# A change to a kernel

A Trainium2 kernel in raw Bass. Each change is traced through the code before it is run; then its result is given, and at the end why.

## The inputs

From the reference program:

~~~python
kernel_name = 'mk_adaln_ffn_d1_seqx_r8_489a11'
~~~

The reference program's inputs, by name, type and shape:

~~~text
x: float32 [8, 128, 256]
cond_2048: float32 [8, 256]
L0_cond_ada_w: float32 [256, 1536]
L0_cond_ada_b: float32 [1536]
L0_cond_qkv_w: float32 [256, 6144]
L0_cond_qkv_b: float32 [6144]
L0_cond_out_w: float32 [2048, 256]
L0_cond_out_b: float32 [256]
L0_cond_ffn_w1: float32 [256, 1024]
L0_cond_ffn_b1: float32 [1024]
L0_cond_ffn_w2: float32 [1024, 256]
L0_cond_ffn_b2: float32 [256]
L0_ffn_W_fc: float32 [1024, 256]
L0_ffn_W_proj: float32 [256, 1024]
~~~

## The kernel

This version passes the check below. Parts that the changes do not touch are left out, as marked.

~~~python
from contextlib import ExitStack
import concourse.bass as bass
from concourse import mybir
F32 = mybir.dt.float32
F32R = mybir.dt.float32r
BF16 = mybir.dt.bfloat16
ALU = mybir.AluOpType
ACT = mybir.ActivationFunctionType
AX = mybir.AxisListType
P = 128
B = 8
D = 256
KD = D // P
H = 16
HG = 4
NG = H // HG
SQ = 4
NQ = B // SQ
TQ = SQ * P
HID = 1024
NC = HID // P
UG = NQ * HG
NU = NG * UG
GROUP = 64
SCALE = float(P) ** -0.5
# ... lines 26 to 29 left out
SHIFT1, SCALE1, GATE1, SHIFT2, SCALE2, GATE2 = (KD * n for n in range(6))
NA = 6 * KD
QB, KB, VB = NA, NA + H, NA + 2 * H
# ... lines 33 to 35 left out
NBIAS = F2B + KD
BQ, BK, BV, BS, BO, BY = 0, 1, 2, 3, 4, 6
def adaln_block(nc, x, cond, ada_w, ada_b, qkv_w, qkv_b, out_w, out_b, ffn_w1, ffn_b1, ffn_w2, ffn_b2,
                w_fc, w_proj, out):
    ctx = ExitStack()
    with ctx:
        def sb(name, shape, dt=F32):
            return ctx.enter_context(nc.sbuf_tensor(name, shape, dt))
        def sem(name):
            return ctx.enter_context(nc.semaphore(name))
        xt = sb("xt", [P, B, D])
        xr = sb("xr", [P, B, D])
        yT = sb("yT", [P, KD, B * P])
# ... lines 49 to 64 left out
        xc = nc.alloc_sbuf_tensor_at("xc", [P, 4, TQ], F32, offset=w1_lo_at)
# ... lines 66 to 75 left out
        k1T = nc.alloc_sbuf_tensor_at("k1T", [P, HG, TQ], F32, offset=pairs_at + HG * TQ * 4)
# ... lines 77 to 79 left out
        kT = sb("kT", [P, TQ])
        o2_hi = sb("o2_hi", [P, TQ], F32R)
        u3 = sb("u3", [P, TQ])
        o2_lo = sb("o2_lo", [P, TQ], F32R)
        prob = sb("prob", [P, 2, SQ, P])
        probT = sb("probT", [P, SQ, P])
# ... lines 86 to 92 stand in the diff
        PIECE = 2 * D
        NS = 2 * PIECE // GROUP
        t_raw = sb("t_raw", [P, 2, PIECE])
# ... lines 96 to 103 left out
        bias = sb("bias", [P, NBIAS])
# ... lines 105 to 132 left out
        xc_hi, xc_lo = (t[:, :].rearrange("p (c t) -> p c t", c=4) for t in (w1_hi, w1_lo))
# ... lines 134 to 137 left out
        bank = [ctx.enter_context(nc.psum_tensor(f"bank{n}", [P, TQ], F32)) for n in range(8)]
        cond_in, arow_in, bias_in, ada1_in, ada2_in = (
            sem(n) for n in ("cond_in", "arow_in", "bias_in", "ada1_in", "ada2_in"))
        x_in = [sem(f"x{n}_in") for n in range(NQ)]
        wqk0_in = sem("wqk0_in")
        wqk_in, wv_in, wo_in, tern_in = sem("wqk_in"), sem("wv_in"), sem("wo_in"), sem("tern_in")
        w1_in, w2_in, out_done_dma = sem("w1_in"), sem("w2_in"), sem("out_stored")
        zeroed, ident_set, half_set = sem("zeroed"), sem("ident_set"), sem("half_set")
        small_t, small_cp = sem("small_t"), sem("small_cp")
        ada_mm, ada_ready, ada_sum = sem("ada_mm"), sem("ada_ready"), sem("ada_sum")
        st_done, mv_done, ve_done, rstd_done, xn_done, xt_done = (
            sem(n) for n in ("st_done", "mv_done", "ve_done", "rstd_done", "xn_done", "xt_done"))
        mod_a, mod_d, xs_hi, xs_lo = sem("mod_a"), sem("mod_d"), sem("xs_hi"), sem("xs_lo")
        x01_hi, xn0_done, xt0_done = sem("x01_hi"), sem("xn0_done"), sem("xt0_done")
        wqk_h, wqk_l, wv_h, wv_l, wo_h, wo_l = (
            sem(n) for n in ("wqk_h", "wqk_l", "wv_h", "wv_l", "wo_h", "wo_l"))
        w1_h, w1_l, w2_h, w2_l = (sem(n) for n in ("w1_h", "w1_l", "w2_h", "w2_l"))
        q_mm, k_mm, s_mm, t_mm, v_mm, pv_mm, out_mm = (
            sem(n) for n in ("q_mm", "k_mm", "s_mm", "t_mm", "v_mm", "pv_mm", "out_mm"))
        exp_done, p_done, v_done, o_h, o_l = (sem(n) for n in ("exp_done", "p_done", "v_done", "o_h", "o_l"))
        q0_done, k0_done, q1_done, k1_done = (sem(n) for n in ("q0_done", "k0_done", "q1_done", "k1_done"))
        p1_mm, p2_mm, p3_mm, p4_mm, p5_mm, p6_mm, p7_mm = (sem(f"p{n}_mm") for n in range(1, 8))
# ... lines 160 to 166 stand in the diff
        gated, gt_mm, xr_done, xrt_mm, xrT_done = (
            sem(n) for n in ("gated", "gt_mm", "xr_done", "xrt_mm", "xrT_done"))
        f1_mm, gelu_done, h_h, h_l, f2_mm, f2_gated, x3_done = (
            sem(n) for n in ("f1_mm", "gelu_done", "h_h", "h_l", "f2_mm", "f2_gated", "x3_done"))
        wt_mm, w1T_done, w2T_done = sem("wt_mm"), sem("w1T_done"), sem("w2T_done")
        relu_done, scaled, last_done = sem("relu_done"), sem("scaled"), sem("last_done")
        z_mm, r_done, r_h, r_l, sq_done, sq_sum, sum_mm, y3_mm, fin = (
            sem(n) for n in ("z_mm", "r_done", "r_h", "r_l", "sq_done", "sq_sum", "sum_mm", "y3_mm", "fin"))
        ones_set, root_done, rms_done, eps_set = sem("ones_set"), sem("root_done"), sem("rms_done"), sem("eps_set")
# ... lines 176 to 181 left out
        BE = BO + 1
# ... lines 183 to 185 left out
        WS_AT = {3: 0, 5: 1, 6: 2, 7: 3}
# ... lines 187 to 200 left out
        def pair(G, a):
            return HG * G + a - 2
        def cols(quad, s=None):
            return slice(quad * TQ, (quad + 1) * TQ) if s is None else slice((quad * SQ + s) * P, (quad * SQ + s + 1) * P)
# ... lines 205 to 262 left out
        def _(pool):
# ... lines 264 to 285 left out
            def rstd_of(e):
                s = slice(e * SQ, (e + 1) * SQ)
                pool.wait_ge(mv_done, e + 1)
                nc.gpsimd.tensor_scalar(var_eps[:, s], mv[:, s, 1], LN_EPS, 1.0, ALU.add, ALU.mult).then_inc(ve_done, 1)
                if e == 0:
                    pool.wait_ge(half_set, 1)
                pool.wait_ge(ve_done, e + 1)
                nc.gpsimd.tensor_tensor(rstd[:, s], var_eps[:, s], neg_half[:, :], ALU.pow).then_inc(rstd_done, 1)
            def normalise(i, j):
                pool.wait_ge(rinv_done, i + 1)
                e = prob[:, j % 2, :, :]
                nc.gpsimd.tensor_tensor(e, e, rinv[:, j % 2, :].unsqueeze(2).broadcast_to([P, SQ, P]),
                                        ALU.mult).then_inc(norm_done, 1)
# ... lines 299 to 301 left out
            def ternary_values(G):
                pool.wait_ge(t_q, G + 1)
                dst = t_w[:, G, :] if isinstance(G, int) else t_w[:, bass.ds(G, 1), :].rearrange("p g n -> p (g n)")
# ... lines 305 to 307 left out
            def weight_sums(G, a0, a1, n):
                s = slice(a0 * P, a1 * P)
                nc.gpsimd.tensor_tensor(ws[:, 0, s], raw_qk[:, 2, s], raw_qk[:, 3, s], ALU.add).then_inc(ws_raw, 1)
                nc.gpsimd.tensor_tensor(ws[:, 2, s], raw_qk[:, 0, s], raw_qk[:, 2, s], ALU.subtract).then_inc(ws_raw, 1)
                pool.wait_ge(ws_raw, n + 1)
                nc.gpsimd.tensor_tensor(ws[:, 1, s], ws[:, 0, s], raw_qk[:, 0, s], ALU.subtract).then_inc(ws_raw, 1)
                pool.wait_ge(ws_raw, n + 3)
                nc.gpsimd.tensor_tensor(ws[:, 3, s], raw_qk[:, 1, s], ws[:, 1, s], ALU.subtract).then_inc(ws_raw, 1)
# ... lines 316 to 318 left out
            def unit(G, j, last=False):
# ... lines 320 to 331 left out
                if last:
                    if j in W1_AT:
                        w1_lo_part(W1_AT[j])
# ... lines 335 to 342 stand in the diff
                if j == 2:
# ... lines 344 to 350 stand in the diff
                    wqk_lo_part(WS_AT[j], HG * G + HG + WS_AT[j] + 1)
                if j in WS_AT:
                    ws_lo_part(G + 1, WS_AT[j])
            rstd_of(0)
# ... lines 355 to 381 left out
        def _(act):
# ... lines 383 to 387 left out
            def wqk_hi_part(a, loaded, loads=wqk_in):
                act.wait_ge(loads, loaded)
                hi_part(wqk_hi[:, :, a * P:(a + 1) * P], raw_qk[:, :, a * P:(a + 1) * P], wqk_h)
# ... lines 391 to 393 left out
            def modulate(e, shift, scale, src):
                quad, xf = e % NQ, xfull if e else xq0
                if e:
                    act.wait_ge(xt_done, e)
                act.wait_ge(ada_ready, 1 if e < NQ else 2)
                if e >= 1:
                    act.wait_ge(xs_lo, KD * e)
                for s in range(SQ):
                    b = quad * SQ + s
                    if e == 0:
                        act.wait_ge(xt0_done, s // 2 + 1)
                        src = bank[6:8] if s > 1 else (bank[BV], bank[BO])
                    m = nc.scalar.activation(xf[:, 0, s * P:(s + 1) * P], src[0][:, s * P:(s + 1) * P], ACT.Identity,
                                             bias=ada[:, shift, b:b + 1], scale=ada[:, scale, b:b + 1])
                m.then_inc(mod_a, 1)
                act.wait_ge(mod_a, e + 1)
                hi_part(x_hi[:, 0, cols(quad)], xf[:, 0, :], xs_hi)
                if e:
                    act.wait_ge(mod_d, e + 1)
                    hi_part(x_hi[:, 1, cols(quad)], xfull[:, 1, :], xs_hi)
            def biased_hi(hi, psum, at, ready, count, hi_sem):
                act.wait_ge(ready, count)
                act.nop(nofuse=True)
                nc.scalar.activation(hi, psum, ACT.Identity, bias=bias[:, bass.ds(at, 1)]).then_inc(hi_sem, 1)
            def keep_v(b, count, src=BV):
# ... lines 419 to 426 stand in the diff
                nc.scalar.activation(p1, bank[BQ][:, :], ACT.Copy).then_inc(p1_cp, 1)
            def copy_u2(G, a):
                act.wait_ge(p6_mm, pair(G, a))
# ... lines 430 to 440 stand in the diff
                act.nop(nofuse=True)
                hi_part(ws_hi[:, :, s], ws[:, :, s], ws_h)
# ... lines 443 to 449 stand in the diff
            def o_hi_part(G, j):
                biased_hi(head_output(j)[0][:, :], bank[BO][:, :], HG * G + VB + j % HG, pv_mm, UG * G + j + 1, o_h)
            def before(G, j):
                return (G, j - 1) if j else (G - 1, UG - 1)
            def copy_xrT(quad, src):
# ... lines 455 to 461 left out
            def keep_p(i):
                act.wait_ge(t_mm, i + 1)
                nc.scalar.activation(probT[:, :, :].rearrange("p s t -> p (s t)"), bank[BV][:, :], ACT.Copy).then_inc(p_done, 1)
            def unit(G, j, last=False):
                i = UG * G + j
                pair_unit = j in PAIR_AT and not last
                if last and j >= UG - 2:
                    keep_p(i - 1)
                if j == 4 and not last:
                    for k in range(KD):
# ... lines 472 to 495 stand in the diff
                    pair_k0(*pair_head(G, j))
                if j == 1:
                    wo_hi_part(0, 16 * G + 16)
                if j == 2:
                    wo_hi_part(1, 16 * G + 16)
                    if not last:
                        wqk_hi_part(0, 32 * G + 64)
                    act.wait_ge(tern_in, 32 * NG if last else 32 * G + 32)
                    nc.scalar.activation(t_bf[:, :], t_raw[:, :, :].rearrange("p a b -> p (a b)"), ACT.Copy).then_inc(t_cast, 1)
# ... lines 505 to 512 left out
            nc.scalar.activation(condT[:, :, :], bank[7][:, 0:KD * B].rearrange("p (k b) -> p k b", k=KD), ACT.Copy).then_inc(small_cp, 1)
            act.wait_ge(small_t, 2)
            nc.scalar.activation(bias[:, 0:NA], bank[6][:, 0:NA], ACT.Copy).then_inc(small_cp, 1)
            wqk_hi_part(0, 32, wqk0_in)
            modulate(0, SHIFT1, SCALE1, bank[0:2])
            for k in range(KD):
# ... lines 519 to 540 stand in the diff
            keep_k0(2, 5)
            wo_hi_part(0, 16)
            with act.Fori(0, NG - 1) as G:
                for g, j in group_units(G, range(2, UG + 2)):
# ... lines 545 to 554 stand in the diff
                n = NC * quad + c
                act.wait_ge(f1_mm, n + 1)
                if n >= 2:
                    act.wait_ge(h_l, n - 1)
                nc.scalar.activation(hbuf[:, n % 2, :], bank[n % 2][:, :], ACT.Gelu,
                                     bias=bias[:, F1B + c:F1B + c + 1]).then_inc(gelu_done, 1)
# ... lines 561 to 573 left out
            nc.scalar.activation(ones[:, :], neg_half[:, 0:2], ACT.Copy, scale=-2.0).then_inc(ones_set, 1)
# ... lines 575 to 598 left out
            def ternary_hidden(quad, c, between=None):
# ... lines 600 to 604 left out
                if c:
                    if c > 2 or quad:
                        act.wait_ge(sq_sum, (NC - 1) * quad + max(c - 2, 0))
                    dst = h2[:, c % 2, :]
                else:
                    dst = h2_sum[:, quad, :]
                nc.scalar.activation(dst, hbuf[:, n % 2, :], ACT.Square).then_inc(sq_done, 1)
# ... lines 612 to 628 left out
            nc.scalar.activation(h2[:, 1, 0:D], bank[Y3[B - 1]][:, 0:D], ACT.Copy, scale=rms[:, B - 1:B]).then_inc(scaled, 1)
            act.wait_ge(fin, B - 1)
            act.dma_start(out[B - 2], xr[:, B - 2, :]).then_inc(out_done_dma, 16)
        @block.vector
        def _(dve):
# ... lines 634 to 643 stand in the diff
                    m = nc.vector.bn_aggr(mv[:, e * SQ + s, :], stats[:, e * SQ + s, :])
                m.then_inc(mv_done, 1)
            def normalise(e, src):
                quad = e % NQ
                dve.wait_ge(mv_done, e + 1)
                dve.wait_ge(rstd_done, e + 1)
                if e == 1:
                    dve.wait_ge(xt0_done, SQ // 2)
                if e > 1:
                    dve.wait_ge(xt_done, e - 1)
                if e == NQ:
                    dve.wait_ge(w1_l, 4)
                xn_e = xn2 if e >= NQ else xn1 if e else xn
                for s in range(SQ):
                    n = e * SQ + s
                    m = nc.vector.tensor_scalar(xn_e[:, s, :], src[:, quad * SQ + s, :], mv[:, n, 0:1], rstd[:, n:n + 1],
                                                ALU.subtract, ALU.mult)
                    if e == 0 and s < SQ - 1:
                        m.then_inc(xn0_done, 1)
                m.then_inc(xn_done, 1)
            def modulate(e, shift, scale, src, between=None):
                quad, xf = e % NQ, xfull if e else xq0
                if e:
                    dve.wait_ge(xt_done, e)
                dve.wait_ge(ada_ready, 1 if e < NQ else 2)
                if e:
                    dve.wait_ge(xs_lo, KD * e)
                for s in range(SQ):
                    b = quad * SQ + s
                    if e == 0:
                        dve.wait_ge(xt0_done, s // 2 + 1)
                        src = bank[6:8] if s > 1 else (bank[BV], bank[BO])
                    m = nc.vector.tensor_scalar(xf[:, 1, s * P:(s + 1) * P], src[1][:, s * P:(s + 1) * P],
                                                ada[:, scale + 1, b:b + 1], ada[:, shift + 1, b:b + 1], ALU.mult, ALU.add)
                m.then_inc(mod_d, 1)
                if between:
                    between()
                dve.wait_ge(mod_d, e + 1)
                if e:
                    split_lo(quad, KD * e)
                else:
                    nc.vector.tensor_copy(x_hi[:, 1, cols(quad)], xf[:, 1, :]).then_inc(x01_hi, 1)
                    dve.wait_ge(x01_hi, 1)
                    x_lo_part(quad, 1, xf)
                    dve.wait_ge(xs_hi, 1)
                    x_lo_part(quad, 0, xf)
            def x_lo_part(quad, k, xf=xfull):
                nc.vector.tensor_tensor(x_lo[:, k, cols(quad)], xf[:, k, :], x_hi[:, k, cols(quad)].bitcast(F32),
                                        ALU.subtract).then_inc(xs_lo, 1)
            def split_lo(quad, count):
                for k in range(KD):
                    dve.wait_ge(xs_hi, count + k)
                    x_lo_part(quad, k)
            def plain_lo(lo, psum, hi, ready, count, lo_sem):
                dve.wait_ge(ready, count)
                nc.vector.tensor_tensor(lo, psum, hi.bitcast(F32), ALU.subtract).then_inc(lo_sem, 1)
            def keep_p(i):
                dve.wait_ge(t_mm, i + 1)
                nc.vector.tensor_copy(probT[:, :, :].rearrange("p s t -> p (s t)"), bank[BV][:, :]).then_inc(p_done, 1)
            def biased(dst, src, at, done):
                nc.vector.tensor_scalar(dst, src, bias[:, at:at + 1], None, ALU.add).then_inc(done, 1)
            def keep_q0(a, G, count):
                dve.wait_ge(q_mm, count)
                biased(qT[:, :], bank[BQ][:, :], HG * G + QB + a, q0_done)
            def keep_qk1(a, G, count, q_src, k_src):
# ... lines 709 to 715 stand in the diff
            def pair_q0(G, a):
                dve.wait_ge(p1_cp, pair(G, a))
                dve.wait_ge(p2_mm, pair(G, a))
                joined(qT[:, :], bank[BK][:, :], HG * G + QB + a, p1, q0_done)
# ... lines 720 to 726 stand in the diff
            def x_sums():
                raw = xc
                nc.vector.tensor_tensor(raw[:, 0, :], xfull[:, 0, :], xq0[:, 0, :], ALU.subtract).then_inc(xc_raw, 1)
                nc.vector.tensor_tensor(raw[:, 2, :], xfull[:, 1, :], xfull[:, 0, :], ALU.subtract).then_inc(xc_raw, 1)
                dve.wait_ge(xc_raw, 1)
# ... lines 732 to 743 stand in the diff
                nc.vector.scalar_tensor_tensor(out=lo[:, :], in0=bank[BO][:, :], scalar=bias[:, bass.ds(HG * G + VB + j % HG, 1)],
# ... lines 745 to 750 stand in the diff
                for c in range(KD):
                    y = yT[:, c, cols(quad)]
                    if last:
                        m = nc.vector.scalar_tensor_tensor(out=y, in0=bank[BY + c][:, :], scalar=bias[:, OB + c:OB + c + 1], in1=y,
                                                           op0=ALU.add, op1=ALU.add)
# ... lines 756 to 767 stand in the diff
                if free:
                    dve.wait_ge(t_done, G)
                dve.wait_ge(t_cast, G + 1)
                w = t_bf[:, :].rearrange("p (s c) -> p s c", c=GROUP)
                nc.vector.tensor_reduce(t_sum[:, :], w, axis=AX.X, op=ALU.add, apply_absolute_value=True).then_inc(t_summed, 1)
                dve.wait_ge(t_summed, G + 1)
                nc.vector.tensor_scalar(t_scale[:, :], t_sum[:, :], 1.0 / GROUP, CLIP, ALU.mult, ALU.max).then_inc(t_scaled, 1)
                dve.wait_ge(t_scaled, G + 1)
                nc.vector.tensor_scalar(t_thr[:, :], t_scale[:, :], HALF_UP, None, ALU.mult).then_inc(t_thrd, 1)
            def ternary_compare(G, sign):
                dve.wait_ge(t_thrd, G + 1)
                w = t_bf[:, :].rearrange("p (s c) -> p s c", c=GROUP)
                dst = (t_up if sign > 0 else t_dn)[:, :].rearrange("p (s c) -> p s c", c=GROUP)
                nc.vector.scalar_tensor_tensor(out=dst, in0=w, scalar=float(sign), in1=t_thr[:, :].unsqueeze(2).broadcast_to([P, NS, GROUP]),
                                               op0=ALU.mult, op1=ALU.is_gt).then_inc(t_cmp, 1)
            def add_residual(quad):
                dve.wait_ge(gt_mm, quad + 1)
                for n in range(2):
                    s = slice(quad * SQ + 2 * n, quad * SQ + 2 * n + 2)
                    m = nc.vector.tensor_tensor(xr[:, s, :].rearrange("p s d -> p (s d)"), bank[BO + 1 - n][:, :],
                                                xt[:, s, :].rearrange("p s d -> p (s d)"), ALU.add)
                m.then_inc(xr_done, 1)
            def unit(G, j, last=False):
                i = UG * G + j
                first, second = (isinstance(i, int) and i == n for n in range(2))
                pair_unit = j in PAIR_AT and not last and not first and not second
                end = last and j >= UG - 2
                if not first and not second:
                    o_lo_part(*before(G, j, 2))
# ... lines 797 to 810 stand in the diff
                    pair_q0(*pair_head(G, j))
                dve.wait_ge(exp_done, i + 1)
                nc.vector.reciprocal(rinv[:, j % 2, :], rowsum[:, j % 2, :]).then_inc(rinv_done, 1)
                if pair_unit:
                    pair_k1(*pair_head(G, j))
                if first:
                    keep_q0(1, 0, 2)
                if last and j == 2:
# ... lines 819 to 835 stand in the diff
            stats_of(0, xt)
            normalise(0, xt)
            def ada_part(n, c0, c1, s0, src):
                dve.wait_ge(small_cp, 2)
                dve.wait_ge(ada_mm, 1 + SQ * n)
                nc.vector.tensor_tensor(ada[:, c0:c1, :], src[:, c0 * B:c1 * B].rearrange("p (c b) -> p c b", b=B),
                                        bias[:, c0:c1].unsqueeze(2).broadcast_to([P, c1 - c0, B]), ALU.add).then_inc(ada_sum, 1)
                dve.wait_ge(ada_sum, n + 1)
                nc.vector.tensor_scalar(ada[:, s0:s0 + KD, :], ada[:, s0:s0 + KD, :], 1.0, None, ALU.add).then_inc(ada_ready, 1)
            ada_part(0, 0, GATE1, SCALE1, bank[5])
# ... lines 846 to 852 stand in the diff
            unit(0, 1)
# ... lines 854 to 862 stand in the diff
                    unit(g, j)
            for j in range(2, UG):
                unit(NG - 1, j, last=True)
            o_lo_part(NG - 1, UG - 2)
            modulate(2, SHIFT2, SCALE2, bank[0:2])
            o_lo_part(NG - 1, UG - 1)
# ... lines 869 to 871 left out
            def x3_steps(quad):
                def gate(c):
                    def step():
# ... lines 875 to 877 left out
                        nc.vector.scalar_tensor_tensor(
                            out=xfull[:, c, :].rearrange("p (s t) -> p s t", s=SQ), in0=bank[BY + c][:, :].rearrange("p (s t) -> p s t", s=SQ),
                            scalar=bias[:, F2B + c:F2B + c + 1], in1=seq_scale(GATE2 + c, quad),
                            op0=ALU.add, op1=ALU.mult).then_inc(f2_gated, 1)
                    return step
                def residual(c):
                    def step():
                        dve.wait_ge(f2_gated, KD * quad + c + 1)
                        dve.wait_ge(xrT_done, quad + 1)
                        nc.vector.tensor_tensor(xfull[:, c, :], xfull[:, c, :], yT[:, c, cols(quad)], ALU.add).then_inc(x3_done, 1)
# ... lines 888 to 891 left out
                nc.vector.tensor_copy((w1T, w2T)[n // 2][:, n % 2 * HID:(n % 2 + 1) * HID],
                                      bank[2 + n][:, :].bitcast(BF16)).then_inc((w1T_done, w2T_done)[n // 2], 1)
            for c in range(NC):
# ... lines 895 to 900 stand in the diff
                    dve.wait_ge(xr_done, 2)
                    stats_of(3, xr)
            normalise(3, xr)
            copy_wT(0)
            copy_wT(1)
            modulate(3, SHIFT2, SCALE2, bank[BO:BO + 2])
# ... lines 907 to 987 left out
        def _(pe):
            def split_mm(dst, terms, start=True, stop=True):
                for n, (ah, al, bh, bl) in enumerate(terms):
                    nc.tensor.matmul(dst, ah, bh, start=start and n == 0, stop=False, skip_group_check=True)
                    nc.tensor.matmul(dst, ah, bl, start=False, stop=False, skip_group_check=True)
                    m = nc.tensor.matmul(dst, al, bh, start=False, stop=stop and n == len(terms) - 1, skip_group_check=True)
                return m
# ... lines 995 to 1005 stand in the diff
                wh, wl = ((wqk_hi, wqk_lo), (ws_hi, ws_lo))[w == "sum"]
                if x == "sum":
                    bh, bl = xc_hi[:, c, :], xc_lo[:, c, :]
                else:
                    bh, bl = x_hi[:, c[0], cols(c[1])], x_lo[:, c[0], cols(c[1])]
                return split_mm(bank[dst][:, :], [(wh[:, n, s], wl[:, n, s], bh, bl)], start=start)
            def pair_p1(G, a):
                pe.wait_ge(wqk_l, head(G, a) + 1)
                product(BQ, "raw", 0, a, "raw", (0, 0), start=True).then_inc(p1_mm, 1)
            def pair_p2(G, a):
# ... lines 1016 to 1021 stand in the diff
                pe.wait_ge(q1_done, head(G, a))
                pe.wait_ge(k1_done, head(G, a))
                product(BE, "sum", 0, a, "sum", 0, start=True).then_inc(p5_mm, 1)
            def pair_p7(G, a):
                pe.wait_ge(u2_cp, pair(G, a))
                product(BQ, "sum", 2, a, "sum", 2).then_inc(p7_mm, 1)
            def pair_p4(G, a):
                pe.wait_ge(u3_cp, pair(G, a))
                product(BQ, "raw", 3, a, "sum", 3).then_inc(p4_mm, 1)
            def pair_p3(G, a):
                pe.wait_ge(k1_done, head(G, a) + 1)
                product(BE, "sum", 3, a, "raw", (1, 1)).then_inc(p3_mm, 1)
# ... lines 1034 to 1037 left out
            def scores(G, j):
# ... lines 1039 to 1041 left out
                pe.wait_ge(k1_done if quad else k0_done, head(G, a) + 1)
# ... lines 1043 to 1053 left out
            def pv(G, j):
                a, quad = j % HG, j // HG
                pe.wait_ge(p_done, UG * G + j + 1)
                if isinstance(G, int) and UG * G + j == NU - 2:
                    pe.wait_ge(o_l, NU - 2)
                pe.wait_ge(v_done, UG * G + SQ * (quad + 1))
                for s in range(SQ):
                    b, h = quad * SQ + s, slice(a * P, (a + 1) * P)
                    m = nc.tensor.matmul(bank[BO][:, s * P:(s + 1) * P], vals[:, b, h], probT[:, s, :], start=True, stop=True)
                m.then_inc(pv_mm, 1)
# ... lines 1064 to 1124 left out
            def last_unit(j, extra=None):
# ... lines 1126 to 1130 left out
                if j == 3:
                    v_block(G, 4, BQ)
                    v_block(G, 5, BK)
                if j == 4:
                    pe.wait_ge(q1_done, head(G, 2) + 1)
                    v_block(G, 6, BE)
                if j == 5:
                    pe.wait_ge(v_done, v_count(G, 6))
# ... lines 1139 to 1154 stand in the diff
            pe.wait_ge(ident_set, 1)
            keep_awake(14)
            pe.wait_ge(cond_in, 16)
# ... lines 1158 to 1161 left out
            nc.tensor.transpose(bank[6][:, 0:NA], arow, ident[0:NA, 0:NA]).then_inc(small_t, 1)
# ... lines 1163 to 1169 left out
            def transpose_x(e, dst):
                src = xn2 if e >= NQ else xn1 if e else xn
                if e == 0:
                    for s in range(SQ):
                        if s < SQ - 1:
                            pe.wait_ge(xn0_done, s + 1)
                        else:
                            pe.wait_ge(xn_done, 1)
                        dst = bank[6:8] if s > 1 else (bank[BV], bank[BO])
                        for k in range(KD):
                            m = nc.tensor.transpose(dst[k][:, s * P:(s + 1) * P], src[:, s, k * P:(k + 1) * P], ident[:, :])
                        if s % 2:
                            m.then_inc(xt0_done, 1)
                    return
                pe.wait_ge(xn_done, e + 1)
                for k in range(KD):
                    for s in range(SQ):
                        m = nc.tensor.transpose(dst[k][:, s * P:(s + 1) * P], src[:, s, k * P:(k + 1) * P], ident[:, :])
                m.then_inc(xt_done, 1)
# ... lines 1189 to 1194 left out
            def first_query():
                pe.wait_ge(wqk_l, 1)
                for k, ready in ((1, x01_hi), (0, xs_hi)):
                    pe.wait_ge(ready, 1)
# ... lines 1199 to 1212 left out
                m.then_inc(v_mm, 1)
            first_query()
            pe.wait_ge(bias_in, 64)
# ... lines 1216 to 1222 stand in the diff
            v_block(0, 1, V_FIRST[1])
            v_block(0, 2, V_FIRST[2])
            pe.wait_ge(mod_a, 2)
            pe.wait_ge(mod_d, 2)
            pe.wait_ge(ada2_in, 16)
            ada_product(GATE1, GATE1 + 2, ada_w2, bank[7])
# ... lines 1229 to 1236 left out
            ada_product(GATE1 + 4, GATE1 + 6, ada_w2, bank[7])
            pe.wait_ge(q1_done, 1)
            pe.wait_ge(k1_done, 1)
            qk_products(2, 0, 0)
            ada_product(GATE1 + 6, GATE1 + 8, ada_w2, bank[7])
            pe.wait_ge(q1_done, 2)
# ... lines 1243 to 1249 stand in the diff
            def transpose_y(quad):
                pe.wait_ge(gated, quad + 1)
                for s in range(SQ):
                    for c in range(KD):
                        m = nc.tensor.transpose(bank[BO + 1 - s // 2][:, (s % 2) * D + c * P:(s % 2) * D + (c + 1) * P],
                                                yT[:, c, cols(quad, s)], ident[:, :])
                m.then_inc(gt_mm, 1)
            def transpose_xr(quad, dst):
                pe.wait_ge(xr_done, quad + 1)
                for c in range(KD):
                    for s in range(SQ):
                        m = nc.tensor.transpose(dst[c][:, s * P:(s + 1) * P], xr[:, quad * SQ + s, c * P:(c + 1) * P], ident[:, :])
                m.then_inc(xrt_mm, 1)
            def transpose_y0():
                pe.wait_ge(o_l, NU - 3)
                transpose_y(0)
# ... lines 1266 to 1271 stand in the diff
                    pe.wait_ge(gelu_done, n - 1)
                split_mm(bank[n % 2][:, :],
                         [(w1_hi[:, k * HID + c * P:k * HID + (c + 1) * P], w1_lo[:, k * HID + c * P:k * HID + (c + 1) * P],
                           x_hi[:, k, cols(quad)], x_lo[:, k, cols(quad)]) for k in range(KD)]).then_inc(f1_mm, 1)
# ... lines 1276 to 1288 left out
            def transpose_fc(k):
                dst = bank[2 + k][:, :].bitcast(BF16)
# ... lines 1291 to 1293 left out
            def transpose_proj(half):
                dst = bank[4 + half][:, :].bitcast(BF16)
# ... lines 1296 to 1312 left out
            pe.wait_ge(w1_l, 4)
            for c in range(NC):
                if c:
# ... lines 1316 to 1322 stand in the diff
                    pe.wait_ge(xrT_done, 1)
                    transpose_y(1)
                if c == 6:
                    pe.wait_ge(t_done, NG)
# ... lines 1327 to 1330 left out
            pe.wait_ge(y_acc, NQ * NG + 1)
            ffn2(0, 0)
            pe.wait_ge(xr_done, 2)
# ... lines 1334 to 1428 left out
~~~

## The check

Each version is built for the chip and then run in the instruction-level simulator with its race detector on. The run must end, and the outputs must be finite and agree with the reference within bounds. A version can fail by a data race, a semaphore race, a deadlock, NaN or inf, wrong values, a read of memory that it has not written, or a refusal by the build. The simulator fills memory that was never written with NaN and refuses most reads of bytes that still belong to an earlier tile. The race detector takes semaphore waits and drains, with what follows from them, as order. Queue order serves between TensorE's matmuls and transposes, except in the row-tile case below; on another engine it does not order a compute instruction's write after an earlier compute instruction's read, whatever the distance. It also counts as data races, when nothing orders them, two engines on one PSUM bank and 32-partition quadrant, reads included; two matmuls from different row tiles of one tiling mode into one bank and quadrant; and two Pool instructions in which different Q7 cores both read or both write the same 16 partitions, the cores being counted from each operand's start partition. A wait on an engine's compute instruction covers its earlier compute instructions. Most reads of SBUF or PSUM bytes last written under another tensor's name are refused, padding included.

## Change 1, to the kernel above

~~~diff
--- before.py
+++ after.py
@@ -86,7 +86,7 @@
         o_hi = sb("o_hi", [P, TQ], F32R)
         o_lo = sb("o_lo", [P, TQ], F32R)
         negmax = sb("negmax", [P, 2, SQ])
-        nbias = sb("nbias", [P, 2, SQ])
+        kbias = sb("kbias", [P, H])
         rowsum = sb("rowsum", [P, 2, SQ])
         rinv = sb("rinv", [P, 2, SQ])
         hbuf = sb("hbuf", [P, 2, TQ])
@@ -160,7 +160,7 @@
         p1_cp, u2_cp, u3_cp = sem("p1_cp"), sem("u2_cp"), sem("u3_cp")
         xc_raw, xc_h, xc_l = sem("xc_raw"), sem("xc_h"), sem("xc_l")
         ws_raw, ws_h, ws_l = sem("ws_raw"), sem("ws_h"), sem("ws_l")
-        max_done, nb_done, rinv_done, y_acc = (sem(n) for n in ("max_done", "nb_done", "rinv_done", "y_acc"))
+        max_done, rinv_done, y_acc = (sem(n) for n in ("max_done", "rinv_done", "y_acc"))
         norm_done = sem("norm_done")
         t_cast, t_summed, t_scaled, t_thrd, t_cmp, t_q, t_done = (
             sem(n) for n in ("t_cast", "t_summed", "t_scaled", "t_thrd", "t_cmp", "t_q", "t_done"))
@@ -335,8 +335,9 @@
                     if j == 5:
                         ternary_signs(G)
                     if j == 6:
+                        rstd_of(2)
+                    if j == 7:
                         ternary_values(G)
-                        rstd_of(2)
                     for n in {3: (0,), 4: (1,), 7: (2, 3)}.get(j, ()):
                         w2_lo_part(n)
                     return
@@ -344,7 +345,7 @@
                     wqk_lo_part(0, HG * G + HG + 1)
                     pool.wait_ge(p1_mm, pair(G, 3))
                     weight_sums(G + 1, 0, 3, 8 * G + 4)
-                if j == 5:
+                if j == 4:
                     pool.wait_ge(p3_mm, pair(G, 3))
                     weight_sums(G + 1, 3, 4, 8 * G + 8)
                 if j in (5, 6, 7):
@@ -419,8 +420,12 @@
                 act.wait_ge(v_mm, count)
                 act.nop(nofuse=True)
                 nc.scalar.activation(vals[:, b, :], bank[src][:, :], ACT.Copy).then_inc(v_done, 1)
+            def scaled_k(dst, psum, a, ready, count, done):
+                act.wait_ge(ready, count)
+                act.nop(nofuse=True)
+                nc.scalar.activation(dst, psum, ACT.Identity, bias=kbias[:, bass.ds(a, 1)], scale=SCALE).then_inc(done, 1)
             def keep_k0(a, count):
-                biased_hi(kT[:, :], bank[BK][:, :], (HG * (NG - 1) if a == HG - 1 else 0) + KB + a, k_mm, count, k0_done)
+                scaled_k(kT[:, :], bank[BK][:, :], (HG * (NG - 1) if a == HG - 1 else 0) + a, k_mm, count, k0_done)
             def copy_p1(G, a):
                 act.wait_ge(p1_mm, pair(G, a))
                 act.nop(nofuse=True)
@@ -430,11 +435,9 @@
                 act.nop(nofuse=True)
                 nc.scalar.activation(u2, bank[BQ][:, :], ACT.Copy).then_inc(u2_cp, 1)
             def copy_u3(G, a):
-                act.wait_ge(p7_mm, pair(G, a))
-                act.nop(nofuse=True)
-                nc.scalar.activation(u3[:, :], bank[BQ][:, :], ACT.Copy).then_inc(u3_cp, 1)
+                scaled_k(u3[:, :], bank[BQ][:, :], HG * G + a, p7_mm, pair(G, a), u3_cp)
             def pair_k0(G, a):
-                biased_hi(kT[:, :], bank[BQ][:, :], HG * G + KB + a, p4_mm, pair(G, a), k0_done)
+                scaled_k(kT[:, :], bank[BQ][:, :], HG * G + a, p4_mm, pair(G, a), k0_done)
             def ws_hi_part(G, a):
                 s = slice(a * P, (a + 1) * P)
                 act.wait_ge(ws_raw, 8 * G + (4 if a == HG - 1 else 0))
@@ -443,7 +446,7 @@
             def exps(i, j, seqs):
                 for s in seqs:
                     e = nc.scalar.activation(prob[:, j % 2, s, :], bank[BS][:, s * P:(s + 1) * P], ACT.Exp,
-                                             bias=nbias[:, j % 2, s:s + 1], scale=SCALE,
+                                             bias=negmax[:, j % 2, s:s + 1],
                                              accum_out=rowsum[:, j % 2, s:s + 1])
                 if SQ - 1 in seqs:
                     e.then_inc(exp_done, 1)
@@ -472,24 +475,24 @@
                         wkeep_v(k, 16 * G + 32)
                 if pair_unit:
                     copy_p1(*pair_head(G, j))
-                act.wait_ge(nb_done, i + 1)
+                act.wait_ge(max_done, i + 1)
                 exps(i, j, range(2))
                 if pair_unit:
                     copy_u2(*pair_head(G, j))
                 exps(i, j, range(2, SQ))
                 if last and j == 2:
                     keep_k0(HG - 1, 7)
-                if not last:
-                    if j in (5, 6, 7):
-                        wqk_hi_part(WS_AT[j], 32 * G + 64)
-                    if j in WS_AT:
-                        ws_hi_part(G + 1, WS_AT[j])
                 if pair_unit:
                     copy_u3(*pair_head(G, j))
                 vs = (V_LAST if last else V_AT).get(j, ())
                 for b, src in vs[:2]:
                     keep_v(b, v_count(G, b), src)
                 o_hi_part(*before(G, j))
+                if not last:
+                    if j in (5, 6, 7):
+                        wqk_hi_part(WS_AT[j], 32 * G + 64)
+                    if j in WS_AT:
+                        ws_hi_part(G + 1, WS_AT[j])
                 for b, src in vs[2:]:
                     keep_v(b, v_count(G, b), src)
                 if pair_unit:
@@ -519,22 +522,23 @@
                 wkeep_v(k, 16)
             act.wait_ge(small_t, 3)
             nc.scalar.activation(bias[:, NA:NBIAS], bank[4][:, 0:NBIAS - NA], ACT.Copy).then_inc(small_cp, 1)
-            act.wait_ge(small_cp, 3)
+            nc.scalar.activation(kbias[:, :], bank[4][:, KB - NA:VB - NA], ACT.Copy, scale=SCALE).then_inc(small_cp, 1)
+            act.wait_ge(small_cp, 4)
             wqk_hi_part(1, 32)
             keep_k0(0, 1)
             wqk_hi_part(2, 32)
             keep_v(0, 1)
-            act.wait_ge(nb_done, 1)
+            act.wait_ge(max_done, 1)
             exps(0, 0, range(SQ))
             keep_k0(1, 2)
             wqk_hi_part(3, 32)
             modulate(1, SHIFT1, SCALE1, bank[6:8])
             for b in range(1, SQ):
                 keep_v(b, b + 1, V_FIRST[b])
-            act.wait_ge(nb_done, 2)
+            act.wait_ge(max_done, 2)
             exps(1, 1, range(SQ))
             for n in range(2):
-                act.wait_ge(xc_raw, 4)
+                act.wait_ge(xc_raw, 3 + n)
                 hi_part(xc_hi[:, 2 * n:2 * n + 2, :], xc[:, 2 * n:2 * n + 2, :], xc_h)
             ws_hi_part(0, 3)
             o_hi_part(0, 0)
@@ -545,10 +549,10 @@
                     unit(g, j)
             for j in range(2, UG):
                 unit(NG - 1, j, last=True)
-            modulate(2, SHIFT2, SCALE2, bank[0:2])
-            keep_p(NU - 1)
             act.wait_ge(half_set, 1)
             nc.scalar.activation(scratch[:, :], neg_half[:, :], ACT.Gelu)
+            keep_p(NU - 1)
+            modulate(2, SHIFT2, SCALE2, bank[0:2])
             o_hi_part(NG - 1, UG - 1)
             w2_hi_part(3)
             def ffn1_gelu(quad, c):
@@ -634,10 +638,12 @@
             nc.vector.memset(yT[:, :, :], 0.0).then_inc(y_acc, 1)
             dve.wait_ge(ident_set, 1)
             nc.vector.tensor_copy(ident_bf[:, :], ident[:, :]).then_inc(ident_set, 1)
-            def stats_of(e, src):
+            def stats_of(e, src, seqs=range(SQ)):
                 quad = e % NQ
-                for s in range(SQ):
+                for s in seqs:
                     m = nc.vector.bn_stats(stats[:, e * SQ + s, :], src[:, quad * SQ + s, :])
+                if SQ - 1 not in seqs:
+                    return
                 m.then_inc(st_done, 1)
                 dve.wait_ge(st_done, e + 1)
                 for s in range(SQ):
@@ -709,7 +715,8 @@
                 dve.wait_ge(q_mm, count)
                 biased(q1T[:, a, :], bank[q_src][:, :], HG * G + QB + a, q1_done)
                 dve.wait_ge(k_mm, count)
-                biased(k1T[:, a, :], bank[k_src][:, :], HG * G + KB + a, k1_done)
+                nc.vector.tensor_scalar(k1T[:, a, :], bank[k_src][:, :], SCALE, kbias[:, HG * G + a:HG * G + a + 1],
+                                        ALU.mult, ALU.add).then_inc(k1_done, 1)
             def joined(dst, src, at, part, done):
                 nc.vector.scalar_tensor_tensor(out=dst, in0=src, scalar=bias[:, bass.ds(at, 1)], in1=part,
                                                op0=ALU.add, op1=ALU.add).then_inc(done, 1)
@@ -720,7 +727,8 @@
             def pair_k1(G, a):
                 dve.wait_ge(u3_cp, pair(G, a))
                 dve.wait_ge(p5_mm, pair(G, a))
-                joined(k1T[:, a, :], bank[BE][:, :], HG * G + KB + a, u3[:, :], k1_done)
+                nc.vector.scalar_tensor_tensor(out=k1T[:, a, :], in0=bank[BE][:, :], scalar=SCALE, in1=u3[:, :],
+                                               op0=ALU.mult, op1=ALU.add).then_inc(k1_done, 1)
             def pair_q1(G, a):
                 dve.wait_ge(p3_mm, pair(G, a))
                 joined(q1T[:, a, :], bank[BE][:, :], HG * G + QB + a, u2, q1_done)
@@ -732,12 +740,12 @@
                 nc.vector.tensor_tensor(raw[:, 1, :], xfull[:, 1, :], raw[:, 0, :], ALU.subtract).then_inc(xc_raw, 1)
                 dve.wait_ge(xc_raw, 3)
                 nc.vector.tensor_tensor(raw[:, 3, :], xq0[:, 1, :], raw[:, 1, :], ALU.subtract).then_inc(xc_raw, 1)
-            def x_sums_lo():
-                for n in range(2):
-                    c = slice(2 * n, 2 * n + 2)
-                    dve.wait_ge(xc_h, n + 1)
-                    nc.vector.tensor_tensor(xc_lo[:, c, :], xc[:, c, :], xc_hi[:, c, :].bitcast(F32),
-                                            ALU.subtract).then_inc(xc_l, 1)
+            def x_sums_lo(n):
+                c = slice(2 * n, 2 * n + 2)
+                dve.wait_ge(xc_raw, 4)
+                dve.wait_ge(xc_h, n + 1)
+                nc.vector.tensor_tensor(xc_lo[:, c, :], xc[:, c, :], xc_hi[:, c, :].bitcast(F32),
+                                        ALU.subtract).then_inc(xc_l, 1)
             def o_lo_part(G, j):
                 hi, lo = head_output(j)
                 dve.wait_ge(o_h, UG * G + j + 1)
@@ -745,6 +753,12 @@
                                                in1=hi[:, :].bitcast(F32), op0=ALU.add, op1=ALU.subtract).then_inc(o_l, 1)
             def before(G, j, n):
                 return (G, j - n) if j >= n else (G - 1, UG + j - n)
+            def gate_y(quad):
+                dve.wait_ge(y_acc, NQ * NG + quad)
+                for c in range(KD):
+                    y = yT[:, c, cols(quad)].rearrange("p (s t) -> p s t", s=SQ)
+                    m = nc.vector.tensor_tensor(y, y, seq_scale(GATE1 + c, quad), ALU.mult)
+                m.then_inc(gated, 1)
             def accumulate(i, G, quad, last=False):
                 dve.wait_ge(out_mm, i + 1)
                 dve.wait_ge(y_acc, NQ * G + quad + 1)
@@ -756,12 +770,6 @@
                     else:
                         m = nc.vector.tensor_tensor(y, bank[BY + c][:, :], y, ALU.add)
                 m.then_inc(y_acc, 1)
-                if last:
-                    dve.wait_ge(y_acc, NQ * G + quad + 2)
-                    for c in range(KD):
-                        y = yT[:, c, cols(quad)].rearrange("p (s t) -> p s t", s=SQ)
-                        m = nc.vector.tensor_tensor(y, y, seq_scale(GATE1 + c, quad), ALU.mult)
-                    m.then_inc(gated, 1)
             def seq_scale(chunk, quad):
                 return ada[:, chunk, quad * SQ:(quad + 1) * SQ].unsqueeze(2).broadcast_to([P, SQ, P])
             def ternary_scale(G, free=False):
@@ -797,14 +805,14 @@
                 dve.wait_ge(s_mm, i + 1)
                 nc.vector.tensor_reduce(negmax[:, j % 2, :], bank[BS][:, :].rearrange("p (s t) -> p s t", s=SQ),
                                         axis=AX.X, op=ALU.max, negate=True).then_inc(max_done, 1)
-                dve.wait_ge(max_done, i + 1)
-                nc.vector.tensor_scalar(nbias[:, j % 2, :], negmax[:, j % 2, :], SCALE, None, ALU.mult).then_inc(nb_done, 1)
                 if not first and not end:
                     keep_p(i - 1)
                 if last and j == UG - 2:
-                    add_residual(0)
+                    gate_y(0)
                 if last and j == UG - 1:
-                    normalise(2, xr)
+                    stats_of(2, xr, range(2, SQ))
+                if last and j == 3:
+                    ternary_scale(G, free=True)
                 if first:
                     normalise(1, xt)
                 if pair_unit:
@@ -819,17 +827,21 @@
                     keep_q0(HG - 1, NG - 1, 7)
                 if last and j == UG - 2:
                     keep_qk1(HG - 1, NG - 1, 8, BQ, BK)
+                    add_residual(0)
+                    dve.wait_ge(xr_done, 1)
+                    stats_of(2, xr, range(2))
+                if last and j == UG - 1:
+                    normalise(2, xr)
                 if j == 5:
                     accumulate(i - 2, G, 0, last)
                 if j == 1 and not second:
                     accumulate(i - 2, G - 1, 1)
-                if last and j == UG - 2:
-                    dve.wait_ge(xr_done, 1)
-                    stats_of(2, xr)
+                if j == 3 and not last:
+                    ternary_scale(G)
                 if j == 3:
-                    ternary_scale(G, free=last)
-                if j in (3, 4):
-                    ternary_compare(G, 1 if j == 3 else -1)
+                    ternary_compare(G, 1)
+                if j == (3 if last else 4):
+                    ternary_compare(G, -1)
                 if pair_unit:
                     pair_q1(*pair_head(G, j))
             dve.wait_ge(x_in[0], 16)
@@ -846,7 +858,7 @@
             modulate(0, SHIFT1, SCALE1, bank[0:2])
             dve.wait_ge(x_in[1], 16)
             stats_of(1, xt)
-            dve.wait_ge(small_cp, 3)
+            dve.wait_ge(small_cp, 4)
             keep_q0(0, 0, 1)
             unit(0, 0)
             modulate(1, SHIFT1, SCALE1, bank[6:8])
@@ -854,9 +866,10 @@
             keep_qk1(0, 0, 3, BQ, BK)
             x_sums()
             keep_qk1(1, 0, 4, BE, BY)
+            x_sums_lo(0)
             keep_q0(2, 0, 5)
+            x_sums_lo(1)
             ada_part(1, GATE1, NA, SCALE2, bank[7])
-            x_sums_lo()
             keep_qk1(2, 0, 6, BE, BY)
             with dve.Fori(0, NG - 1) as G:
                 for g, j in group_units(G, range(2, UG + 2)):
@@ -895,6 +908,7 @@
                 h_lo_part(0, c)
                 if c == 1:
                     accumulate(NU - 1, NG - 1, 1, last=True)
+                    gate_y(1)
                 if c == 4:
                     add_residual(1)
                 if c == 5:
@@ -995,11 +1009,9 @@
             def project(dst, qk, a, quad):
                 return split_mm(dst[:, :], [(wqk_hi[:, qk * KD + k, a * P:(a + 1) * P], wqk_lo[:, qk * KD + k, a * P:(a + 1) * P],
                                              x_hi[:, k, cols(quad)], x_lo[:, k, cols(quad)]) for k in range(KD)])
-            def qk_products(a, G, quad, banks=(BQ, BK), between=None):
+            def qk_products(a, G, quad, banks=(BQ, BK)):
                 pe.wait_ge(wqk_l, HG * G + a + 1)
                 project(bank[banks[0]], 0, a, quad).then_inc(q_mm, 1)
-                if between:
-                    between()
                 project(bank[banks[1]], 1, a, quad).then_inc(k_mm, 1)
             def product(dst, w, n, a, x, c, start=False):
                 s = slice(a * P, (a + 1) * P)
@@ -1016,6 +1028,7 @@
                 product(BK, "raw", 1, a, "raw", (1, 0), start=True).then_inc(p2_mm, 1)
             def pair_p6(G, a):
                 pe.wait_ge(ws_l, pair(G, a))
+                pe.wait_ge(xc_l, 2)
                 pe.wait_ge(p1_cp, pair(G, a))
                 product(BQ, "sum", 1, a, "sum", 1).then_inc(p6_mm, 1)
             def pair_p5(G, a):
@@ -1139,16 +1152,17 @@
                     v_block(G, 7, BE)
                 if j == UG - 2:
                     pe.wait_ge(v_done, v_count(G, 5))
-                    qk_products(HG - 1, G, 1, between=extra)
+                    qk_products(HG - 1, G, 1)
+                    extra()
                 out_product(*before(G, j, 2))
                 if j == UG - 2:
                     pe.wait_ge(xr_done, 1)
                 pv(*before(G, j, 1))
                 if j == UG - 1:
-                    transpose_x(2, bank[0:2])
                     pe.wait_ge(exp_done, NU)
                     transpose_xr(0, (bank[BO + 1], bank[BS]))
                     transpose_p(i, j % 2)
+                    transpose_x(2, bank[0:2])
             def keep_awake(n):
                 for _ in range(n):
                     nc.tensor.transpose(bank[BS][:, 0:P], ident[:, :], ident[:, :])
@@ -1216,7 +1230,7 @@
             nc.tensor.transpose(bank[4][:, 0:NBIAS - NA], brow, ident[0:NBIAS - NA, 0:NBIAS - NA]).then_inc(small_t, 1)
             project(bank[BK], 1, 0, 0).then_inc(k_mm, 1)
             first_values()
-            pe.wait_ge(small_cp, 3)
+            pe.wait_ge(small_cp, 4)
             scores(0, 0)
             qk_products(1, 0, 0)
             transpose_x(1, bank[6:8])
@@ -1243,7 +1257,6 @@
             pe.wait_ge(k1_done, 2)
             qk_products(2, 0, 1, (BE, BY))
             pe.wait_ge(ada_ready, 2)
-            pe.wait_ge(xc_l, 2)
             with pe.Fori(0, NG - 1) as G:
                 for g, j in group_units(G, range(2, UG + 2)):
                     unit(g, j)
@@ -1266,6 +1279,7 @@
             for j in range(2, UG):
                 last_unit(j, extra=transpose_y0 if j == UG - 2 else None)
             out_product(NG - 1, UG - 2)
+            pv(NG - 1, UG - 1)
             def ffn1(quad, c):
                 n = NC * quad + c
                 if n >= 2:
@@ -1316,7 +1330,6 @@
                     ffn1(0, c)
                 else:
                     first_ffn1()
-                    pv(NG - 1, UG - 1)
                 if c == 2:
                     out_product(NG - 1, UG - 1)
                 if c == 5:
~~~

### Trace

1. Hunks in the diff's order.
 - `nbias` [P,2,4] becomes `kbias` [P,16]; `nb_done` is dropped.
 - Pool: in the last units `rstd_of(2)` stays at j=6 and `ternary_values` goes to j=7; `weight_sums(G+1,3,4)` goes from j=5 to j=4.
 - ACT: `scaled_k` is used for k0 and u3; Exp takes `negmax`; the `wqk_hi`/`ws_hi` parts move behind `o_hi_part`; `kbias` is filled (`small_cp` 4); the `xc_raw` wait becomes `3 + n`; Gelu warm-up and `keep_p(NU-1)` come before `modulate(2)`.
 - DVE: `stats_of` can be split; k1 is scaled; `x_sums_lo(n)` is split and earlier; `gate_y` is separate; ternary work, residual and `normalise(2)` are reordered in the last units.
 - PE: the `xc_l` wait moves into `pair_p6`; `transpose_y0` follows both projections; `transpose_x(2)` follows `transpose_p`; `pv(3,7)` comes before ffn1.

2. Is the scaling right on every k path? `keep_k0` gives SCALE*psum + SCALE*kb. `keep_qk1` does mult SCALE, then add `kbias`. In a pair, u3 = SCALE*BQ + kbias and k1 = SCALE*BE + u3, so the bias enters once; k0 after p4 is SCALE*BQ + kbias. Scores then carry SCALE already, `negmax` is their negated maximum, and Exp has no scale. The result is the same softmax. The index is at most 15, inside 16 columns.

3. Who writes `kbias` before its readers? ACT copies `bank[4][:, KB - NA:VB - NA]`, columns 16 to 32, which are the key biases because bias column NA is bank column 0. It waits for `small_t` 3. ACT and DVE readers wait for `small_cp` 4, and PE waits for 4 before `scores(0, 0)`. A scalar pointer plus an immediate is legal on DVE, and ScalarE takes a [P,1] bias. Growth is 32 bytes a partition, and the total cannot be formed from the printed lines.

4. `negmax` is now read by ACT directly. DVE in unit i overwrites slot j%2, last read by exp i-2; unit i-2 on DVE waited `exp_done` i-1, which covers it. ACT waits `max_done` i+1 before reading, and that also keeps the reduction's BS read away from ACT's.

5. `xc` and `xc_lo` lie on the same bytes (`offset=w1_lo_at` against the view of `w1_lo`). Can the early `x_sums_lo(0)` spoil anything? Increment order is raw0=1, raw2=2, raw1=3, raw3=4. ACT's n=0 needs channels 0 and 1, complete at 3; n=1 needs 4. DVE raw3 reads raw1; `dve.wait_ge(xc_raw, 4)` orders the overwrite behind that read, and `xc_h` n+1 orders it behind ACT's read. No later read under the name `xc` touches an overwritten half.

6. Can that wait hang? ACT reaches `xc_raw` after `exps(1,1)`, which needs `max_done` 2 from `unit(0, 1)`, earlier on DVE. PE needs `q1_done` 2 and `k1_done` 2, both given by `keep_qk1(1,...)` before `x_sums_lo(0)`. `ada_part(1)` still follows on DVE and meets `ada_mm` 5.

7. The `xc_l` wait left the loop entry. The PE call order of p5 and p6 is in left-out lines; could p5 read `xc_lo` early? PE still waits `ada_ready` 2 before the loop, and DVE issues `ada_part(1)` after `x_sums_lo(1)`. A wait on that instruction covers the earlier DVE writes, and those waited on `xc_h`. Either order is safe.

8. Pool j=4 waits `p3_mm` >= 4G+1, for head 3. Head 3 of quad 0 is scored at j=3, so its products belong to unit 2; the exact PE lines are left out. `ws` block 3 was read by ACT and Pool before `ws_l` reached the value p6 waits for, so `p3_mm` covers them. `raw_qk` of G+1 is loaded: at j=2 Pool's `wqk_lo_part(0)` waited on `wqk_h`, issued by ACT after `wqk_in` 32G+64. Counts: 4, then 8G+8, then 8G+12, matching `ws_hi_part`.

9. ACT's hi parts now follow `o_hi_part(j-1)`, which waits `pv_mm` 8G+j. That pv needs the normalised j-1, produced by Pool a unit earlier. Pool's lo parts of unit j wait on ACT of unit j, and ACT does not wait on anything Pool does after them. At j=4 the pair for head 0 needs only block 0, its `wqk` part from j=2 and its `ws` part from j=3. There is no cycle, and later writes only ease the write-after-read cases.

10. Last j=3: `ternary_scale(3, free=True)` waits `t_done` 3 and `t_cast` 4; ACT casts at unit 2. Both compares follow on DVE, so `t_cmp` has the same total before Pool's signs at j=5.

11. Last j=6. DVE: max 31, then `gate_y(0)` waiting `y_acc` 8. The memset gives 1 and seven accumulates give 8, the last at j=5. Then `exp_done` 31, `keep_qk1`, and `add_residual(0)` waiting `gt_mm` 1. PE: projections, `o_l` 29, `gated` 1, transposes into banks 5 and 4. Bank 5 held value block 7; `pv(3,4)` in unit 5 already waited `v_done` 32. Bank 4 is covered by `o_l` 29. PE waits `xr_done` 1 before `pv(3,5)`. DVE's `exp_done` 31 needs ACT's `keep_p(29)`, whose transpose has to precede that pv; its line is left out, but the pv itself depends on it. `extra` is non-None exactly at j=6.

12. Stats split: sequences 0 and 1 at j=6 after `xr_done` 1, returning early; 2 and 3 at j=7 increment `st_done` to 3. That wait covers the earlier two, so `bn_aggr` reads finished statistics. `mv_done` becomes 3.

13. Last j=7: does Pool block? Unit 6 normalises 30, then `rstd_of(2)` waits `mv_done` 3. DVE reaches it after `s_mm` 32, which needs nothing Pool does after normalising 30. DVE then waits `exp_done` 32, does the reciprocal, and `normalise(2)` waits `rstd_done` 3. Pool goes on to normalise 31. PE: `transpose_xr`, `transpose_p(31)`, then `transpose_x(2)` on `xn_done` 3. ACT's `keep_p(31)` gets `t_mm` 32 before `modulate(2)` waits `xt_done` 2. Banks 0 and 1 were released by `q1_done`/`k1_done`, waited on in the scores.

14. `pv(3,7)` early: `p_done` 32 comes from ACT before `modulate(2)`. Bank 4 still holds output 30; DVE's `o_lo_part(3,6)` precedes its `modulate(2)`. The preceding `out_product(3,6)` must take that output; its wait is in left-out lines, and the old order relied on the same product before this pv. `keep_p(31)` overwrites `probT` after PE's `pv(3,6)`, since `t_mm` 32 is later on PE and MATMULs complete in program order, as the Trainium skill's TensorE page states.

15. `gate_y(1)` waits `y_acc` 9, reached by the accumulate before it (which waits 8). `transpose_y(1)` needs `gated` 2 at c=5; DVE supplies it at c=1. Pool's `ternary_values` at j=7 precedes PE's `t_done` 4 wait at c=6.

16. Weighing: no fault found. The riskiest new access is the in-place `xc_lo` write over `xc`, closed by `dve.wait_ge(xc_raw, 4)` with `xc_h`; next is the last-unit reordering, whose waits form no cycle in the printed lines. The forecast is a pass, with leftover doubt about left-out PE lines.

Verdict before the run: it passes the check (chance of passing: 85 in 100).

### Result

The version passed the check. It also gave the right result on a Trainium2 chip.

## Why change 1 passed

A near version deadlocked:

~~~text
DeadlockException: Deadlock detected!
simulate(): machine quiescent with 44 timeline(s) still parked — deadlock:
  core 0 I-139: parked on SemWait { wait: SyncWait { sync_type: semaphore, id: 215, ant_name: Some("fin"), wait_mode: sem_ge_imm, wait_value: Some(1), wait_reg: None }, receive_overhead_ns: 0 }
  core 0 I-1464: parked on SemWait { wait: SyncWait { sync_type: semaphore, id: 180, ant_name: Some("y_acc"), wait_mode: sem_ge_imm, wait_value: Some(9), wait_reg: None }, receive_overhead_ns: 7 }
[cut]
~~~

From that version to this one:

~~~diff
--- before.py
+++ after.py
@@ -755,5 +755,5 @@
                 return (G, j - n) if j >= n else (G - 1, UG + j - n)
             def gate_y(quad):
-                dve.wait_ge(y_acc, NQ * NG + quad + 1)
+                dve.wait_ge(y_acc, NQ * NG + quad)
                 for c in range(KD):
                     y = yT[:, c, cols(quad)].rearrange("p (s t) -> p s t", s=SQ)
~~~

The easiest place to break was the gate taken out of `accumulate`. The new `gate_y` must wait for a `y_acc` count that a changed call order can still reach. The memset gives 1. By the last j=5, quad 0 has been accumulated for four groups and quad 1 for three, so the count is 8 when `gate_y(0)` runs at `j == UG - 2`. `dve.wait_ge(y_acc, NQ * NG + quad)` asks for exactly 8. The old inline wait, `NQ * G + quad + 2` at G = 3, gave the same number.

The near version asked for `NQ * NG + quad + 1`, which is 9. Only `accumulate(NU - 1, NG - 1, 1, last=True)` brings 9, and it stands later on the same vector queue at c == 1, so that queue blocks itself. The message shows a park on `y_acc` with `wait_value: Some(9)`, which fits this wait. It does not name the engine, but the other printed wait for 9, `pe.wait_ge(y_acc, NQ * NG + 1)` before `ffn2(0, 0)`, stands behind `transpose_y0` on the PE queue, and that needs `gated` 1 from the blocked `gate_y(0)`. The park on `fin` at 1 is likely downstream. Even past that point, its `gate_y(1)` would ask for 10, which no printed increment gives (not run). The rule comes from the code: a count supplied only by a later instruction of the waiting queue never arrives.

The trace in hindsight. The forecast was right. Step 11 decided it: `y_acc` 8 from the memset and seven accumulates, with the last at j=5. Step 15 closes the second gate at 9. Steps 8, 9, 11, 13 and 14 rested partly on left-out PE lines: the unit that holds the head 3 products, the absence of a cycle through Pool, the transpose before `keep_p(29)`, the query-side release of bank 0, and the wait inside `out_product(NG - 1, UG - 2)`. The simulator pass settles those doubts for the checker. The chip run gave the right result but does not by itself prove every ordering.

To carry over. When a wait is moved out of a helper and hard-coded for its last call, recount the semaphore at each new call site. Check that no increment it needs stands later on the waiting engine's own queue.
